# A change to a kernel

A Trainium2 kernel in raw Bass. Each change is traced through the code before it is run; then its result is given, and at the end why.

## The inputs

From the reference program:

~~~python
kernel_name = 'mk_decoder_preln_d1_seqx_r4_24f6f0'
~~~

The reference program's inputs, by name, type and shape:

~~~text
x: float32 [2, 1024, 256]
ctx_1024: float32 [2, 77, 256]
L0_attn_qkv_w: float32 [256, 768]
L0_attn_qkv_b: float32 [768]
L0_attn_out_w: float32 [256, 256]
L0_attn_out_b: float32 [256]
L0_attn_g_attn: float32 [256]
L0_attn_b_attn: float32 [256]
L0_attn_g1: float32 [256]
L0_attn_b1: float32 [256]
L0_attn_g2: float32 [256]
L0_attn_b2: float32 [256]
L0_attn_w_ctx: float32 [256, 256]
L0_attn_w_x: float32 [256, 256]
L0_attn_b_inl: float32 [256]
L0_attn_ff_w1: float32 [256, 1024]
L0_attn_ff_b1: float32 [1024]
L0_attn_ff_w2: float32 [1024, 256]
L0_attn_ff_b2: float32 [256]
L0_xattn_Wq: float32 [256, 256]
L0_xattn_bq: float32 [256]
L0_xattn_Wk: float32 [256, 256]
L0_xattn_bk: float32 [256]
L0_xattn_Wv: float32 [256, 256]
L0_xattn_bv: float32 [256]
L0_xattn_Wo: float32 [256, 256]
L0_xattn_bo: float32 [256]
L0_ffn_W_in: float32 [2040, 256]
L0_ffn_b_in: float32 [2040]
L0_ffn_W_out: float32 [256, 2040]
~~~

## The kernel

This version passes the check below. Parts that the changes do not touch are left out, as marked.

~~~python
from contextlib import ExitStack
import concourse.bass as bass
from concourse import mybir
F32 = mybir.dt.float32
F32R = mybir.dt.float32r
BF16 = mybir.dt.bfloat16
ALU = mybir.AluOpType
ACT = mybir.ActivationFunctionType
AX_X = mybir.AxisListType.X
P = 128
BATCH, SEQ, D = 2, 1024, 256
TOK = BATCH * SEQ
KT = D // P
CH = 512
NCH = TOK // CH
# ... lines 16 to 18 left out
CTXP = 78
FF = 1024
FT = FF // P
NITER, DT = 8, 0.1
WPIECE = (KT * FF + FT * D) // NITER
# ... lines 24 to 27 left out
WT = 2 * P * KT + 2 * D
XQUADS = BATCH * KT * 2
XROWS = 3 * 2 * HD
CK = BATCH * CTXP
# ... lines 32 to 36 left out
for _name, _n in [("bqk", 4), ("g_attn", 2), ("b_attn", 2), ("bo", 2), ("g1", 2), ("b1", 2), ("binl", 2),
                  ("g2", 2), ("b2", 2), ("ffb1", FT), ("ffb2", 2), ("xbq", 2), ("xbk", 2), ("xbo", 2),
# ... lines 39 to 42 left out
QUADS = HT // 4
ITS = KT * BATCH
def layer(nc, a, out_t):
    r3 = nc.dram_tensor("r3", (ITS, HT, SEQ), F32).ap()
    xr3 = nc.dram_tensor("xr3", (BATCH * KT, HT, SEQ), F32).ap()
    ctx = ExitStack()
    with ctx:
        def sb(name, shape, dt=F32, stack=ctx):
            return stack.enter_context(nc.sbuf_tensor(name, shape, dt))
# ... lines 52 to 55 left out
        def sem(name):
            return ctx.enter_context(nc.semaphore(name))
        psum = ctx.enter_context(nc.psum_tensor("psum", [P, 8, CH], F32))
        pflat = psum[:].rearrange("p b n -> p (b n)")
        def bank(i, n=CH):
            return psum[:, i, 0:n]
# ... lines 62 to 69 left out
        vbias = sb("vbias", [P, D])
        b1_scaled = sb("b1_scaled", [P, KT])
        res = sb("res", [P, KT, TOK])
        nrm, nrm_lo = with_low("nrm", [P, KT, TOK])
        stage = sb("stage", [P, QUADS, SEQ])
# ... lines 75 to 82 left out
        w3 = sb("w3", [P, KT, 3 * D], F32, s_w3)
        def v_(name, i=0, rows=P):
            at = VEC[name][0] + i
            return vec[0:rows, at:at + 1]
# ... lines 87 to 105 left out
        wx4 = sb("wx4", [P, KT, 4 * D])
        sel = sb("sel", [P, 2 * P], BF16)
        xk2 = sb("xk2", [P, 2, KT, 4, CK], F32R)
        xvq = sb("xvq", [P, BATCH, KT * P // HD, 32])
        xsums = sb("xsums", [P, BATCH * KT, SEQ // HD])
        xrecip = sb("xrecip", [P, BATCH * KT, SEQ // HD])
# ... lines 112 to 121 left out
        ctx_t = early[:, 0, 0:KT * CK].rearrange("p (k n) -> p k n", k=KT)
        xk_hi = early[:, 0, KT * CK:2 * KT * CK].rearrange("p (k n) -> p k n", k=KT)
        xk_lo = early[:, 0, 2 * KT * CK:3 * KT * CK].rearrange("p (k n) -> p k n", k=KT)
        xvbias = early[:, 1, 0:D]
        sel_f = early[:, 1, D:2 * D]
        wx01 = early[:, 1, 2 * D:4 * D].rearrange("p (k n) -> p k n", k=KT)
# ... lines 128 to 136 left out
        xq_b = [None] * BATCH
# ... lines 138 to 153 left out
        quot_b = [sb(f"quot_b{b}", [P, 2, KT, SEQ], F32, s_late) for b in range(BATCH)]
# ... lines 155 to 160 left out
        wff, wff_lo = with_low("wff", [P, KT * FF + FT * D])
        wff_hi = sb("wff_hi", [P, KT * FF + FT * D])
        tree_hi = sb("tree_hi", [P, 2, KT, CH])
        xk_raw = stage[:].rearrange("p h n -> p (h n)")[:, 0:KT * 4 * CK]\
# ... lines 165 to 171 left out
        class Norm:
            total, mean, d_ready, sq, sqs, var, sd, rs, bc = [
                sem(f"ln_{s}") for s in ("total", "mean", "d_ready", "sq", "sqs", "var", "sd", "rs", "bc")]
            def __init__(self, at, src, ready, per, d, bank, signals, gain=None, plus=0,
                         scratch=scratch):
                self.src, self.ready, self.per, self.plus, self.d = src, ready, per, plus, d
                self.bank, self.gain, self.scratch = bank, gain, scratch
                self.at = at * NCH
                self.out, self.scaled, self.hi = [sem(f"ln{at + 1}_{n}") if n in signals else None
                                                  for n in ("out", "scaled", "hi")]
            def square(self, c):
                return self.scratch[:, :, c % 2 * CH:(c % 2 + 1) * CH]
            def sum_of(self, what, c):
                return self.scratch[:, what, (2 + c % 2) * CH:(3 + c % 2) * CH]
        res1, res2, res4, res5 = sem("res1"), sem("res2"), sem("res4"), sem("res5")
# ... lines 187 to 193 stand in the diff
            sem(n) for n in ("rs2", "r1sq", "v2", "sd2", "xl_ready", "b1_set")]
        qk_ps, qk_hi, qk_raw, qk_lo, v_ps, v_done, keys_one = [
            sem(n) for n in ("qk_ps", "qk_hi", "qk_raw", "qk_lo", "v_ps", "v_done", "keys_one")]
        mx_ps, mx_free, mx_row, mx_turned, mx_neg = [
            sem(n) for n in ("mx_ps", "mx_free", "mx_row", "mx_turned", "mx_neg")]
# ... lines 199 to 202 left out
        num_in = [[sem(f"num_in{b}{i}") for i in range(2)] for b in range(BATCH)]
        rec, rec_st = sem("rec"), sem("rec_st")
        den_in = [sem(f"den_in{b}") for b in range(BATCH)]
        xq_ps, xq_hi_s, xq_free, xk_ps, xk_hi_s, xk_free, xv_ps, xv_done = [
            sem(n) for n in ("xq_ps", "xq_hi_s", "xq_free", "xk_ps", "xk_hi_s", "xk_free", "xv_ps", "xv_done")]
# ... lines 208 to 214 left out
        y_ready, z_ps, u_ready, lag_ready, c_ps, c_ready, z_set = [
            sem(n) for n in ("y_ready", "z_ps", "u_ready", "lag_ready", "c_ps", "c_ready", "z_set")]
# ... lines 217 to 269 left out
        def skewed(*stages, chunks=NCH):
            for step in range(chunks + max(lag for _, lag in stages)):
                for stage, lag in stages:
                    if 0 <= step - lag < chunks:
                        stage(step - lag)
# ... lines 275 to 293 left out
        by_batch = [range(b * NCH // BATCH, (b + 1) * NCH // BATCH) for b in range(BATCH)]
# ... lines 295 to 298 left out
        UNITS = 2 * NCH
        def unit_at(u):
            return slice((u // 2) * CH, (u // 2 + 1) * CH)
        def state(n):
            return (nrm, act_u)[n % 2]
        def ff1_bank(m):
            return (2, 3, 0, 1)[m % 4]
        def piece(i):
            return slice(i * WPIECE, (i + 1) * WPIECE)
        def pieces_in(n):
# ... lines 309 to 314 stand in the diff
            return xq_b[c // 2][:, part, m, c % 2 * CH:(c % 2 + 1) * CH]
        def xq_bank(c):
            return (6, 7, 7, 7)[c]
        def slot_of(n, i):
# ... lines 319 to 346 left out
        def _(sp):
            for c in range(NCH):
                if c == 1:
                    sp.wait_ge(c_in, 16 * 4)
                sp.dma_start(nrm[:, :, c * CH:(c + 1) * CH], a["xT"][:, :, c * CH:(c + 1) * CH]).then_inc(x_in[c], 16)
# ... lines 352 to 377 left out
            def pack_self(n):
                b, m, qd = place(n)
                sp.wait_ge(o_done, 2 * n + 2)
                sp.dma_start(sums[64 * qd:64 * qd + 64, 2 * b + m, :], stage[HD:P:32, qd, :]).then_inc(sum_in[qd], 16)
                for h in range(4):
                    sp.dma_start(nrm[64 * qd + HD * h:64 * qd + HD * h + HD, m, b * SEQ:(b + 1) * SEQ],
                                 stage[32 * h:32 * h + HD, qd, :]).then_inc(num_in[b][qd], 16)
# ... lines 385 to 425 left out
            for t, n in ((wx4[:], "wx4"), (ctx_t, "ctxT"), (sel_f, "sel"), (xvbias, "xvbias")):
# ... lines 427 to 430 left out
            for r in range(3):
                for pair in range(4):
                    rows = slice(32 * pair, 32 * pair + 32)
                    sp.dma_start(xk_raw[32 * r:32 * r + 32, :, pair, :], (xk_lo if r == 1 else xk_hi)[rows])\
# ... lines 435 to 456 left out
            def pack_values(n):
                b, m, qd = cross(n)
                sp.wait_ge(xo_done, 2 * n + 2)
                for h in range(4):
                    sp.dma_start(quot_b[b][64 * qd + HD * h:64 * qd + HD * h + HD, 0, m, :],
                                 stage[32 * h:32 * h + HD, qd, :]).then_inc(xnum_in[qd], 16)
# ... lines 463 to 492 left out
            for c in range(NCH):
                sp.wait_ge(tree_out, c + 2)
                sp.dma_start(out_t[:, :, c * CH:(c + 1) * CH], res[:, :, c * CH:(c + 1) * CH]).then_inc(out_st, 16)
            sp.wait_ge(out_st, 16 * NCH)
        @block.gpsimd
        def _(pool):
# ... lines 499 to 546 left out
            pool.tensor_scalar(wx01[:], w3[:, :, 2 * D:3 * D], DT * DT, None, ALU.mult).then_inc(wx01_ready, 1)
# ... lines 548 to 559 left out
            for c in range(NCH):
                pool.wait_ge(ln3.d_ready, 2 * (ln3.at + c) + 2)
                for m in range(KT):
                    pool.tensor_tensor(res[:, m, cols_of(c)], res[:, m, cols_of(c)], x0[:, m, cols_of(c)], ALU.add)\
                        .then_inc(x0_added, 1)
            pool.wait_ge(xk_hi_s, KT)
            pool.wait_ge(c_ps, UNITS)
            for h in range(P // HD):
                ins = pool.tensor_scalar(kbd[:, h, :].rearrange("p (k n) -> p k n", k=KT), xk_hi, v_("hmask", h),
# ... lines 569 to 572 left out
            for j in range(2):
                ins = pool.tensor_scalar(xk2[0:XROWS + 2, j].rearrange("p m s n -> p (m s) n"),
                                         xk_raw[0:XROWS + 2].rearrange("p m s n -> p (m s) n"),
                                         v_("jmask", j, XROWS + 2), None, ALU.mult)
            ins.then_inc(xkeys, 1)
            pool.wait_ge(xkeys, 2)
            def pack_sums(n):
                b, m, qd = cross(n)
                pool.wait_ge(xo_done, 2 * n + 2)
                pool.dma_start(xsums[64 * qd:64 * qd + 64, 2 * b + m, :], stage[HD:P:32, qd, :]).then_inc(xsum_in[qd], 16)
# ... lines 583 to 607 left out
        def _(act):
# ... lines 609 to 612 left out
            def square(L):
                def chunk(c):
                    act.wait_ge(L.d_ready, 2 * (L.at + c) + 2)
                    if L.at + c >= 2:
                        act.wait_ge(L.sqs, L.at + c - 1)
                    act.activation(L.square(c), L.d[:, :, cols_of(c)], ACT.Square).then_inc(L.sq, 1)
                return chunk
            def deviation(L):
                def chunk(c):
                    act.wait_ge(L.var, L.at + c + 1)
                    if L.at + c >= 2:
                        act.wait_ge(L.rs, L.at + c - 1)
                    act.activation(sd[:, c % 2, 0, :], bank(L.bank(c), TPC), ACT.Sqrt, bias=v_("eps"))\
                        .then_inc(L.sd, 1)
                return chunk
            def second_deviation(c):
                act.wait_ge(v2, c + 1)
                act.activation(sd[:, c % 2, 1, :], sd[:, c % 2, 1, :], ACT.Sqrt, bias=v_("eps")).then_inc(sd2, 1)
            def first_bias(c):
                for k in range(KT):
                    act.wait_ge(ln1.scaled, 2 * c + k + 1)
                    act.activation(nrm[:, k, cols_of(c)], nrm[:, k, cols_of(c)], ACT.Identity, bias=v_("b_attn", k))\
                        .then_inc(ln1.out, 1)
            def qk_high(c, t):
# ... lines 637 to 641 left out
                act.activation(nat_hi[:, t, at].bitcast(F32R), qk_bank(c, t), ACT.Identity, bias=v_("bqk", t))\
                    .then_inc(qk_hi, 1)
                act.activation(nat_lo[:, t, at].bitcast(F32), qk_bank(c, t), ACT.Identity, bias=v_("bqk", t))\
# ... lines 645 to 651 left out
            square(ln1)(0)
            deviation(ln1)(0)
            square(ln1)(1)
            second_deviation(0)
            deviation(ln1)(1)
            second_deviation(1)
            first_bias(0)
            square(ln1)(2)
            qk_high(0, 2)
            first_bias(1)
            deviation(ln1)(2)
            qk_high(0, 0)
            square(ln1)(3)
# ... lines 665 to 668 left out
            deviation(ln1)(3)
# ... lines 670 to 677 left out
            def read_out(n, c):
# ... lines 679 to 684 left out
                act.activation(stage[:, qd, c * CH:(c + 1) * CH], bank(4), ACT.Copy).then_inc(o_done, 1)
            for n in range(XQUADS):
                for s, (c, kt, q0, diag, first, last) in enumerate(self_steps):
                    g = n * SSTEPS + s
                    for p in range(2):
                        act.wait_ge(st_ps, 2 * g + p + 1)
                        act.activation(prob[:, s % 2, p, :, q0:CH], psum[:, 2 * p:2 * p + 2, q0:CH], ACT.Exp, scale=SCALE)\
# ... lines 692 to 698 left out
                if n == 4:
                    act.wait_ge(qk_ps, len(QK_TILES))
                    for i, w in enumerate(("wo", "wctx", "wx")):
                        act.dma_start(w3[:, :, i * D:(i + 1) * D], a[w]).then_inc(w_out3, 16)
            read_out(XQUADS - 1, 1)
            def attention_out(c):
                for m in range(KT):
                    act.wait_ge(op_ps, 2 * c + m + 1)
                    act.activation(attn_o[:, m, cols_of(c)], bank(2 * (c % 2) + m), ACT.Identity, bias=v_("bo", m))\
                        .then_inc(ctx_ready, 1)
            def first_state(c):
                for k in range(KT):
                    act.wait_ge(b1_set, 1)
                    act.wait_ge(ln2.scaled, 2 * c + k + 1)
                    act.activation(nrm[:, k, cols_of(c)], nrm[:, k, cols_of(c)], ACT.Identity,
                                   bias=b1_scaled[:, k:k + 1], scale=1 / (DT * DT)).then_inc(y_ready, 1)
            def context_term(c):
                act.wait_ge(c_ps, 2 * c + 2)
                act.wait_ge(res1, c + 1)
                for m in range(KT):
                    act.activation(attn_o[:, m, cols_of(c)], bank(2 * c + m), ACT.Identity, bias=v_("binl", m))\
                        .then_inc(c_ready, 1)
            skewed((first_state, 5), (context_term, 6), (deviation(ln2), 3), (square(ln2), 2), (attention_out, 0))
            def drive(n, u):
                act.wait_ge(z_ps, UNITS * n + 2 * (u // 2) + 2)
                if n > 0:
                    act.wait_ge(lag_ready, UNITS * (n - 1) + u + 1)
                if n == 0:
                    act.activation(state(n + 1)[:, u % 2, unit_at(u)], bank(u), ACT.Tanh, bias=v_("binl", u % 2))\
                        .then_inc(u_ready, 1)
                else:
                    act.activation(state(n + 1)[:, u % 2, unit_at(u)], bank(u), ACT.Tanh).then_inc(u_ready, 1)
            def set_context(n, u):
                act.wait_ge(u_ready, UNITS * n + u + 1)
                act.activation(bank(u), attn_o[:, u % 2, unit_at(u)], ACT.Copy).then_inc(z_set, 1)
            for n in range(NITER):
                for c in range(NCH):
                    for u in (2 * c, 2 * c + 1):
                        drive(n, u)
                    if n < NITER - 1:
                        for u in (2 * c, 2 * c + 1):
                            set_context(n, u)
                    if n == NITER - 1 and c == 2:
                        square(ln3)(0)
                if n == 0:
                    act.wait_ge(wff_in, 16)
                for i in pieces_in(n):
                    act.activation(rounded(wff_hi[:, piece(i)]), wff[:, piece(i)], ACT.Copy).then_inc(wff_h, 1)
            def third_high(c):
                for k in range(KT):
                    act.wait_ge(ln3.scaled, 2 * c + k + 1)
# ... lines 750 to 767 stand in the diff
                act.activation(rounded(xq_part(c, m, 0)), bank(xq_bank(c)), ACT.Identity, bias=v_("xbq", m))\
                    .then_inc(xq_hi_s, 1)
            for c in range(NCH):
                norm, nc = norm_beside(c)
                for m in range(FT + 1):
                    if m < FT:
                        act.wait_ge(ff1_ps, FT * c + m + 1)
                        if m == 0:
                            act.wait_ge(ff2_ps, c + 1)
                        act.activation(hid[:, m, :], bank(ff1_bank(m)), ACT.Gelu, bias=v_("ffb1", m)).then_inc(gelu, 1)
# ... lines 778 to 784 stand in the diff
                deviation(norm)(nc)
                if c == 2:
                    xq_high(0, 0)
                    xq_high(0, 1)
# ... lines 789 to 798 stand in the diff
                    if g >= 2:
                        act.wait_ge(xpv_ps, g - 1)
                    act.activation(xprob[0:CTX, g % 2, p, :, :], psum[0:CTX, 2 * p:2 * p + 2, :], ACT.Exp, scale=SCALE)\
                        .then_inc(xprob_ready, 1)
            def cross_out(g):
# ... lines 804 to 808 left out
                act.activation(stage[:, n % 2, g % 2 * CH:(g % 2 + 1) * CH], bank(4), ACT.Copy).then_inc(xo_done, 1)
            xq_high(2, 0)
            for g in range(2 * XQUADS):
# ... lines 812 to 816 left out
                if g == 1:
                    square(ln4)(3)
                if g == 2:
                    deviation(ln4)(3)
                if g in (4, 5):
                    xq_high(3, g - 4)
                if g in (13, 14):
                    square(ln5)(g - 13)
            deviation(ln5)(0)
            cross_out(2 * XQUADS - 1)
            deviation(ln5)(1)
            def tree_high(c):
# ... lines 829 to 831 left out
                act.activation(rounded(tree_hi[:, c % 2]), nrm[:, :, cols_of(c)], ACT.Copy).then_inc(ln5.hi, 1)
# ... lines 833 to 848 left out
            def last_norm(g):
                if g == 6:
                    square(ln5)(2)
                if g == 8:
                    deviation(ln5)(2)
                if g == 11:
                    tree_high(2)
                if g == 12:
                    square(ln5)(3)
                if g == 14:
                    deviation(ln5)(3)
# ... lines 860 to 863 left out
        def _(dve):
            def total(L):
                def chunk(c):
                    dve.wait_ge(*((x_in[c], 16) if L.ready is None else (L.ready, L.per * (c + 1) + L.plus)))
                    if L.at + c >= 2:
                        dve.wait_ge(L.mean, L.at + c - 1)
                    dve.tensor_tensor(L.sum_of(0, c), L.src[:, 0, cols_of(c)], L.src[:, 1, cols_of(c)], ALU.add)\
                        .then_inc(L.total, 1)
                return chunk
            def center(L):
                def chunk(c):
                    dve.wait_ge(L.mean, L.at + c + 1)
                    for k in range(KT):
                        dve.tensor_tensor(L.d[:, k, cols_of(c)], L.src[:, k, cols_of(c)], bank(L.bank(c)), ALU.subtract)\
                            .then_inc(L.d_ready, 1)
                return chunk
            def total_squares(L):
                def chunk(c):
                    dve.wait_ge(L.sq, L.at + c + 1)
                    if L.at + c >= 2:
                        dve.wait_ge(L.var, L.at + c - 1)
                    dve.tensor_tensor(L.sum_of(1, c), L.square(c)[:, 0], L.square(c)[:, 1], ALU.add).then_inc(L.sqs, 1)
                return chunk
            def invert(L):
                def chunk(c):
                    dve.wait_ge(L.sd, L.at + c + 1)
                    if L.at + c >= 2:
                        dve.wait_ge(L.bc, L.at + c - 1)
                    dve.reciprocal(rs[:, c % 2, 0, :], sd[:, c % 2, 0, :]).then_inc(L.rs, 1)
                return chunk
            def scale(L):
                def chunk(c):
                    dve.wait_ge(L.bc, L.at + c + 1)
                    for k in range(KT):
                        at, r = nrm[:, k, cols_of(c)], bank(L.bank(c))
                        if L.gain:
                            dve.scalar_tensor_tensor(at, at, v_(L.gain, k), r, ALU.mult, ALU.mult).then_inc(L.scaled, 1)
                        else:
                            dve.tensor_tensor(at, at, r, ALU.mult).then_inc(L.out, 1)
                return chunk
# ... lines 904 to 919 left out
            def scale_twice(c):
                dve.wait_ge(ln1.bc, c + 1)
                for k in range(KT):
                    at = res[:, k, cols_of(c)]
                    dve.tensor_tensor(at, at, bank(ln1.bank(c)), ALU.mult).then_inc(rs2, 1)
                dve.wait_ge(rs2, 2 * c + 2)
                for k in range(KT):
                    dve.scalar_tensor_tensor(nrm[:, k, cols_of(c)], res[:, k, cols_of(c)], v_("g_attn", k), bank(4),
                                             ALU.mult, ALU.mult).then_inc(ln1.scaled, 1)
# ... lines 929 to 951 left out
            def normalize(c):
# ... lines 953 to 956 left out
                num = nrm[:, :, cols_of(c)]
                dve.tensor_tensor(num, num, den[:, KT * b:KT * b + KT, at], ALU.mult).then_inc(attn_ready, 1)
            total(ln1)(0)
            center(ln1)(0)
            total(ln1)(1)
            total_squares(ln1)(0)
            center(ln1)(1)
            invert_first(0)
            total_squares(ln1)(1)
            invert_second(0)
            invert_first(1)
            total(ln1)(2)
            scale_twice(0)
            invert_second(1)
            center(ln1)(2)
            scale_twice(1)
            total_squares(ln1)(2)
            total(ln1)(3)
            invert_first(2)
            center(ln1)(3)
            dve.wait_ge(consts, 1)
            for u in range(SUNITS):
                maximum(0, u)
                if u == 1:
                    invert_second(2)
                    total_squares(ln1)(3)
# ... lines 983 to 1012 left out
            def add_attention(c):
                dve.wait_ge(ctx_ready, 2 * c + 2)
                at = cols_of(c)
                dve.tensor_tensor(res[:, :, at], attn_o[:, :, at], res[:, :, at], ALU.add).then_inc(res1, 1)
            skewed((normalize_late, 0), (scale(ln2), 5), (invert(ln2), 4), (total_squares(ln2), 3), (center(ln2), 2),
                   (add_attention, 1), (total(ln2), 1))
            def add_state(c):
                for m in range(KT):
                    dve.wait_ge(y_ready, UNITS * NITER + 2 * c + m + 1)
                    at = res[:, m, cols_of(c)]
                    dve.scalar_tensor_tensor(at, nrm[:, m, cols_of(c)], DT * DT, at, ALU.mult, ALU.add).then_inc(res2, 1)
            def third_low(c):
                for k in range(KT):
                    dve.wait_ge(ln3.hi, 2 * c + k + 1)
                    dve.scalar_tensor_tensor(rounded(nrm_lo[:, k, cols_of(c)]), nrm[:, k, cols_of(c)], v_("b2", k),
                                             nrm_hi[:, c, k, :], ALU.add, ALU.subtract).then_inc(ln3.out, 1)
            def advance(n, u):
                now, nxt = state(n)[:, u % 2, unit_at(u)], state(n + 1)[:, u % 2, unit_at(u)]
                dve.wait_ge(u_ready, UNITS * n + u + 1)
                if n == 0:
                    dve.scalar_tensor_tensor(nxt, now, 1 - DT * DT, nxt, ALU.mult, ALU.add).then_inc(y_ready, 1)
                else:
                    dve.wait_ge(lag_ready, UNITS * (n - 1) + u + 1)
                    dve.scalar_tensor_tensor(nxt, lag[:, u % 2, unit_at(u)], DT - 1, nxt, ALU.mult, ALU.add)\
                        .then_inc(y_ready, 1)
            def look_back(n, u):
                dve.wait_ge(y_ready, UNITS * (n + 1) + u + 1)
                dve.scalar_tensor_tensor(lag[:, u % 2, unit_at(u)], state(n + 1)[:, u % 2, unit_at(u)],
                                         -(2 - DT - DT * DT) / (1 - DT), state(n)[:, u % 2, unit_at(u)],
                                         ALU.mult, ALU.add).then_inc(lag_ready, 1)
            def split_low(i):
                dve.wait_ge(wff_h, i + 1)
# ... lines 1045 to 1053 stand in the diff
                    dve.wait_ge(zeros_set, 5)
                    dve.tensor_tensor(xvq[0:CTX, b, :, 0:HD], bank(6 + b, D)[0:CTX].rearrange("p (h d) -> p h d", d=HD),
                                      xvbias[0:CTX, :].rearrange("p (h d) -> p h d", d=HD), ALU.add).then_inc(xv_done, 1)
            for n in range(NITER - 1):
                for c in range(NCH):
# ... lines 1059 to 1064 left out
            last = NITER - 1
            for c in range(NCH):
                if c == 2:
                    center(ln3)(0)
                if c == 3:
                    total_squares(ln3)(0)
                for u in (2 * c, 2 * c + 1):
                    advance(last, u)
                if c < 2:
                    add_state(c)
                    total(ln3)(c)
            center(ln3)(1)
            invert(ln3)(0)
# ... lines 1078 to 1088 stand in the diff
                dve.scalar_tensor_tensor(rounded(xq_part(c, m, 1)), bank(xq_bank(c)), v_("xbq", m),
                                         xq_part(c, m, 0), ALU.add, ALU.subtract).then_inc(xq_free, 1)
            def cross_max(n, i):
                at = slot_of(n, i)
                dve.wait_ge(xmx_ps, at + 1)
                dve.tensor_reduce(xrow_max[:, n % 2, :].rearrange("q (j p i) -> q p j i", j=2, p=2)[:, :, :, i],
                                  bank(slot_bank(at), 4 * CTXP).rearrange("q (p j k) -> q p j k", p=2, j=2),
# ... lines 1096 to 1100 left out
                    dve.wait_ge(xq2_in[(n - 2) % 3], q_loaded(n - 2))
                dve.tensor_scalar(neg_max[:, n % 2, :], bank(slot_bank(at), P)[0:32], -1.0, None, ALU.mult)\
                    .then_inc(xmx_free, 1)
            for c in range(NCH):
                norm, nc = norm_beside(c)
# ... lines 1106 to 1120 stand in the diff
                invert(norm)(nc)
# ... lines 1122 to 1135 stand in the diff
                if c == 3:
                    for i in range(8):
                        cross_max(0, i)
                    cross_max(1, 0)
                    cross_neg(0)
# ... lines 1141 to 1144 left out
                for m in range(KT):
                    at = res[:, m, cols_of(c)]
                    dve.scalar_tensor_tensor(at, bank(4 + m), v_("ffb2", m), at, ALU.add, ALU.add).then_inc(res4, 1)
            def add_cross(c, m):
                dve.wait_ge(xo_ps, 2 * c + m + 1)
                at = res[:, m, cols_of(c)]
                dve.scalar_tensor_tensor(at, bank(xo_bank(c, m)), v_("xbo", m), at, ALU.add, ALU.add).then_inc(res5, 1)
# ... lines 1152 to 1162 left out
            def tree_low(c):
                dve.wait_ge(ln5.hi, c + 1)
                at = cols_of(c)
                dve.tensor_tensor(rounded(nrm_lo[:, :, at]), nrm[:, :, at], tree_hi[:, c % 2], ALU.subtract)\
                    .then_inc(ln5.scaled, 1)
            cross_neg(1)
            total(ln4)(3)
            xq_low(2, 0)
            for g in range(2 * XQUADS):
# ... lines 1172 to 1174 left out
                if g == 4:
                    scale(ln4)(3)
# ... lines 1177 to 1181 left out
                if g == 1:
                    center(ln4)(3)
                if g == 2:
                    total_squares(ln4)(3)
                if g == 3:
                    invert(ln4)(3)
# ... lines 1188 to 1196 left out
                if g == 12:
                    normalize_cross(1)
                    add_cross(0, 1)
                    total(ln5)(0)
                    add_cross(1, 0)
                if g == 13:
                    center(ln5)(0)
                    add_cross(1, 1)
                    total(ln5)(1)
                if g == 14:
                    total_squares(ln5)(0)
                    center(ln5)(1)
                if g == 15:
                    total_squares(ln5)(1)
            invert(ln5)(0)
            scale(ln5)(0)
            tree_low(0)
            invert(ln5)(1)
            scale(ln5)(1)
# ... lines 1216 to 1225 left out
            def mask(st):
# ... lines 1227 to 1230 left out
                dve.scalar_tensor_tensor(masked[:, st.buf], psum[:, 4:6, :], 0.0, silu[:, st.buf],
# ... lines 1232 to 1235 left out
            def add_out(st):
# ... lines 1237 to 1239 left out
                dve.tensor_tensor(res[:, :, st.at], psum[:, 6:8, :], res[:, :, st.at], ALU.add).then_inc(tree_out, 1)
            def last_norm(g):
# ... lines 1242 to 1247 left out
                if g == 4:
                    add_cross(3, 0)
                    total(ln5)(2)
                if g == 5:
                    add_cross(3, 1)
                    total(ln5)(3)
                if g == 6:
                    center(ln5)(2)
                if g == 7:
                    total_squares(ln5)(2)
                if g == 9:
                    invert(ln5)(2)
                if g == 10:
                    scale(ln5)(2)
                if g == 11:
                    tree_low(2)
                if g == 12:
                    center(ln5)(3)
                if g == 13:
                    total_squares(ln5)(3)
                if g == 15:
                    invert(ln5)(3)
                if g == 16:
                    scale(ln5)(3)
# ... lines 1272 to 1275 left out
        def _(pe):
            pe.wait_ge(c_in, 64)
            def mean(L):
                def chunk(c):
                    pe.wait_ge(L.total, L.at + c + 1)
                    pe.matmul(bank(L.bank(c)), mean_w[:], L.sum_of(0, c), start=True, stop=True).then_inc(L.mean, 1)
                return chunk
            def variance(L):
                def chunk(c):
                    pe.wait_ge(L.sqs, L.at + c + 1)
                    for t in range(TPC):
                        mm = pe.matmul(bank(L.bank(c))[:, t:t + 1], L.sum_of(1, c)[:, t * P:(t + 1) * P],
                                       mean_w[:, 0:1], start=True, stop=True)
                    mm.then_inc(L.var, 1)
                return chunk
            def spread_out(L):
                def chunk(c):
                    pe.wait_ge(L.rs, L.at + c + 1)
                    if L is ln1 and c >= 1:
                        pe.wait_ge(L.scaled, 2 * c)
                    for i in range(2 if L is ln1 else 1):
                        for t in range(TPC):
                            mm = pe.matmul(bank((L.bank(c), 4)[i])[:, t * P:(t + 1) * P],
                                           rs[:, c % 2, i, t:t + 1].to_broadcast([P, P]), ident[:],
                                           start=True, stop=True)
                    mm.then_inc(L.bc, 1)
                return chunk
            def qk_projection(c, t):
# ... lines 1304 to 1310 left out
                for k in range(KT):
                    mm = pe.matmul(qk_bank(c, t), w3[:, k, t * P:(t + 1) * P], nrm[:, k, cols_of(c)],
                                   start=k == 0, stop=k == 1)
                mm.then_inc(qk_ps, 1)
            def values_of(u):
# ... lines 1316 to 1318 left out
                for t in range(2):
                    for k in range(KT):
                        at = (2 * u + t) * P
                        mm = pe.matmul(bank(2 + u % 2)[:, t * D:(t + 1) * D], nrm[:, k, at:at + P],
                                       w3[:, k, 2 * D:3 * D], start=k == 0, stop=k == 1)
# ... lines 1324 to 1362 left out
            def weigh(n, s):
# ... lines 1364 to 1373 left out
                for h in range(4):
                    mm = pe.matmul(psum[32 * h:32 * h + 32, 4, q0:CH], vq[:, qd, kt, h, :],
# ... lines 1376 to 1383 left out
            mean(ln1)(0)
            mean(ln1)(1)
            variance(ln1)(0)
            variance(ln1)(1)
            spread_out(ln1)(0)
            mean(ln1)(2)
            spread_out(ln1)(1)
            qk_projection(0, 2)
            qk_projection(0, 0)
            variance(ln1)(2)
            qk_projection(0, 3)
            mean(ln1)(3)
# ... lines 1396 to 1400 left out
            spread_out(ln1)(2)
            variance(ln1)(3)
# ... lines 1403 to 1406 left out
            for u in range(6, SUNITS):
                unit(0, u)
                if u == 9:
                    spread_out(ln1)(3)
# ... lines 1411 to 1450 left out
            def context_part(c):
                if c < 2:
                    pe.wait_ge(ctx_ready, 2 * c + 6)
                else:
                    pe.wait_ge(ln2.scaled, 2 * (c + 1))
                for m in range(KT):
                    for k in range(KT):
                        mm = pe.matmul(bank(2 * c + m), w3[:, k, D + m * P:D + (m + 1) * P], attn_o[:, k, cols_of(c)],
                                       start=k == 0, stop=k == 1)
                    mm.then_inc(c_ps, 1)
            skewed((project(w3, 0, nrm, attn_ready, 1, op_ps, lambda c: 2 * (c % 2), ctx_ready), 0),
                   (spread_out(ln2), 4), (variance(ln2), 3), (mean(ln2), 1), (context_part, 5))
            pe.wait_ge(wx01_ready, 1)
            def xq_projection(c, m):
                pe.wait_ge(ln4.out, 2 * c + 2)
                pe.wait_ge(xq_free, 2 * c + m)
                for k in range(KT):
                    mm = pe.matmul(bank(xq_bank(c)), wx4[:, k, m * P:(m + 1) * P], nrm[:, k, cols_of(c)],
                                   start=k == 0, stop=k == 1)
                mm.then_inc(xq_ps, 1)
            def cross_unit(n, i):
# ... lines 1472 to 1479 left out
                pe.matmul(bank(slot_bank(at), 4 * CTXP).rearrange("q (h k) -> q h k", h=4),
                          rounded(xq_b[b][:, 0, m, i * P:(i + 1) * P]),
                          kbd[:, 4 * qd:4 * qd + 4, m * CK + b * CTXP:m * CK + (b + 1) * CTXP],
# ... lines 1483 to 1487 left out
            def cross_scores(g, p):
# ... lines 1489 to 1494 left out
                for j in range(2):
                    mm = pe.matmul(psum[0:CTX, 2 * p + j, :], xk2[0:XROWS + 2, j, m, 2 * qd + p, b * CTXP:b * CTXP + CTX],
                                   xq2[0:XROWS + 2, n % 3, p, s * CH:(s + 1) * CH], start=True, stop=True)
                mm.then_inc(xst_ps, 1)
            def cross_weigh(g):
# ... lines 1500 to 1504 left out
                for h in range(4):
                    mm = pe.matmul(psum[32 * h:32 * h + 32, 4, :], xvq[0:CTX, b, 8 * m + 4 * qd + h, :],
                                   xprob[0:CTX, g % 2, h // 2, h % 2, :], start=True, stop=True)
                mm.then_inc(xpv_ps, 1)
            def cross_project(c, m):
# ... lines 1510 to 1512 left out
                for k in range(KT):
                    mm = pe.matmul(bank(xo_bank(c, m)), wx4[:, k, 3 * D + m * P:3 * D + (m + 1) * P],
                                   quot_b[c // 2][:, 0, k, c % 2 * CH:(c % 2 + 1) * CH], start=k == 0, stop=k == 1)
                mm.then_inc(xo_ps, 1)
            def advance(n, c):
                pe.wait_ge(y_ready, UNITS * n + 2 * c + 2)
                if n == 0:
                    pe.wait_ge(c_ready, 2 * c + 2)
                else:
                    pe.wait_ge(z_set, UNITS * (n - 1) + 2 * c + 2)
                for m in range(KT):
                    for k in range(KT):
                        mm = pe.matmul(bank(2 * c + m), wx01[:, k, m * P:(m + 1) * P], state(n)[:, k, cols_of(c)],
                                       start=False, stop=k == 1, skip_group_check=True)
                    mm.then_inc(z_ps, 1)
# ... lines 1528 to 1552 stand in the diff
                        cross_unit(0, i)
                if k == 4:
                    cross_unit(0, 6)
                    cross_unit(0, 7)
                    cross_unit(1, 0)
# ... lines 1558 to 1560 left out
                    for i in {5: (1, 2), 6: (3, 4, 5), 7: (6, 7)}[k]:
                        cross_unit(1, i)
            pe.wait_ge(wff_l, NITER)
            for c in range(NCH):
                norm, nc = norm_beside(c)
# ... lines 1566 to 1573 stand in the diff
                                   nrm_lo[:, k, cols_of(c)], k == 0, k == KT - 1)
# ... lines 1575 to 1586 stand in the diff
                    for m in range(KT):
# ... lines 1588 to 1605 stand in the diff
            for g in range(2 * XQUADS):
                n, s = g // 2, g % 2
                if s == 0:
                    pe.wait_ge(xq2_in[n % 3], q_loaded(n))
                    if 2 <= n + 1 < XQUADS:
# ... lines 1611 to 1625 left out
                if g == 1:
                    pe.wait_ge(xq_free, 6)
                    mean(ln4)(3)
                if g == 2:
                    variance(ln4)(3)
                if g == 3:
                    spread_out(ln4)(3)
# ... lines 1633 to 1643 left out
                if g == 13:
                    mean(ln5)(0)
                    pe.wait_ge(res5, 2)
                    cross_project(1, 1)
                if g == 14:
                    variance(ln5)(0)
                    pe.wait_ge(res5, 3)
                    mean(ln5)(1)
                if g == 15:
                    variance(ln5)(1)
            cross_weigh(2 * XQUADS - 1)
            spread_out(ln5)(0)
            spread_out(ln5)(1)
            pe.wait_ge(xkeys, 1)
            def logits(st):
                if st.tree == 0:
                    pe.wait_ge(ln5.scaled, st.chunk + 1)
                if st.chunk == 0:
                    pe.wait_ge(wt_l, st.tree + 1)
                hi, lo = hi_of(st.tree), lo_of(st.tree)
                for half in range(2):
                    if 2 * st.g + half >= 3:
                        pe.wait_ge(silu_ready, 2 * st.g + half - 2)
                    for k in range(KT):
                        o = k * 2 * P + half * P
                        mm = three(pe, bank(logit_bank(st.g, half)), hi[:, o:o + P], lo[:, o:o + P],
# ... lines 1670 to 1682 left out
            def outputs(st):
# ... lines 1684 to 1686 left out
                hi, lo = hi_of(st.tree), lo_of(st.tree)
                for m in range(KT):
                    for half in range(2):
                        o = 2 * P * KT + half * D + m * P
                        mm = three(pe, bank(6 + m), hi[:, o:o + P], lo[:, o:o + P],
# ... lines 1692 to 1694 left out
            def last_norm(g):
# ... lines 1696 to 1703 left out
                if g == 6:
                    pe.wait_ge(res5, 2 * NCH)
                    mean(ln5)(2)
                if g == 8:
                    variance(ln5)(2)
                if g == 10:
                    spread_out(ln5)(2)
                if g == 12:
                    pe.wait_ge(ln5.out, 6)
                    mean(ln5)(3)
                if g == 14:
                    variance(ln5)(3)
                if g == 16:
                    spread_out(ln5)(3)
            tree_steps(logits, counts, outputs, last_norm)
INS = ["xT", "vec", "ident", "causal", "mean_w", "wqkv", "vbias", "wo", "wctx", "wx", "wff", "wx4", "wt", "wtb",
       "sel", "ctxT", "xvbias"]
def kernel(**inp):
# ... lines 1722 to 1741 left out
    vec = {"bqk": cols(qkv_b[:2 * D]), "bo": cols(f[A + "out_b"]), "binl": cols(f[A + "b_inl"]),
           "ffb1": cols(f[A + "ff_b1"]), "ffb2": cols(f[A + "ff_b2"]), "xbq": cols(f[X + "bq"]),
           "xbk": cols(f[X + "bk"]), "xbo": cols(f[X + "bo"]),
# ... lines 1745 to 1748 left out
    for n in ("g_attn", "b_attn", "g1", "b1", "g2", "b2"):
        vec[n] = cols(f[A + n])
    win = f[T + "W_in"].reshape(TREES, NODES, KT, P).transpose(0, 3, 2, 1)
    wout = f[T + "W_out"].T.reshape(TREES, NODES, D)
# ... lines 1753 to 1757 left out
    wt[:, :INNER, 2 * P * KT:2 * P * KT + D], wt[:, :, 2 * P * KT + D:WT] = wout[:, :INNER], wout[:, INNER:]
    context = np.concatenate([f["ctx_1024"], f["ctx_1024"][:, -1:]], 1).reshape(BATCH * CTXP, D)
    q, k = np.arange(P)[:, None], np.arange(P)[None]
    arrays = {
        "xT": tiles(f["x"].reshape(TOK, D).T),
# ... lines 1763 to 1765 left out
        "mean_w": np.full((P, P), 1.0 / D, np.float32),
        "wqkv": tiles(f[A + "qkv_w"]),
        "vbias": np.tile(qkv_b[None, 2 * D:], (P, 1)),
        "wo": tiles(f[A + "out_w"]), "wctx": tiles(f[A + "w_ctx"]), "wx": tiles(f[A + "w_x"]),
        "wff": np.concatenate([tiles(f[A + n]).reshape(P, -1) for n in ("ff_w1", "ff_w2")], 1),
        "wx4": np.concatenate([tiles(f[X + n].T) for n in ("Wq", "Wk", "Wv", "Wo")], 2),
# ... lines 1772 to 1783 left out
    return np.ascontiguousarray(r.results[0]["out_t"].transpose(2, 1, 0).reshape(BATCH, SEQ, D))
~~~

## The check

Each version is built for the chip and then run in the instruction-level simulator with its race detector on. The run must end, and the outputs must be finite and agree with the reference within bounds. A version can fail by a data race, a semaphore race, a deadlock, NaN or inf, wrong values, a read of memory that it has not written, or a refusal by the build. The simulator fills memory that was never written with NaN and refuses most reads of bytes that still belong to an earlier tile.

## Change 1, to the kernel above

~~~diff
--- before.py
+++ after.py
@@ -187,7 +187,7 @@
         ln1 = Norm(0, nrm, None, 0, res, lambda c: c, ("out", "scaled"))
         ln2 = Norm(1, res, res1, 1, nrm, lambda c: (5, 6, 4, 7)[c], ("scaled",), "g1",
                    scratch=scratch2)
-        ln3 = Norm(2, res, res2, 2, nrm, lambda c: (0, 1, 6, 7)[c], ("out", "scaled", "hi"), "g2")
+        ln3 = Norm(2, res, res2, 2, nrm, lambda c: (0, 5, 6, 7)[c], ("out", "scaled", "hi"), "g2")
         ln4 = Norm(3, res, res4, 2, nrm, lambda c: 6 + c % 2, ("out",), plus=2)
         ln5 = Norm(4, res, res5, 2, nrm, lambda c: (7, 5, 3, 3)[c], ("out", "scaled", "hi"))
         rs2, r1sq, v2, sd2, xl_ready, b1_set = [
@@ -309,6 +309,8 @@
             return range(n, min(n + 1, NITER - 1)) if n != NITER - 2 else range(NITER - 2, NITER)
         def norm_beside(c):
             return (ln3, 2) if c == 0 else (ln4, c - 1)
+        def context_bank(m):
+            return psum[:, 4, m * D:m * D + BATCH * CTXP]
         def cross(n):
             return n // 4, n // 2 % 2, n % 2
         def xq_part(c, m, part):
@@ -750,18 +752,17 @@
                     act.activation(rounded(nrm_hi[:, c, k, :]), nrm[:, k, cols_of(c)], ACT.Identity,
                                    bias=v_("b2", k)).then_inc(ln3.hi, 1)
             def context_keys():
+                act.wait_ge(xk_ps, KT)
                 for m in range(KT):
-                    act.wait_ge(xk_ps, m + 1)
-                    act.activation(xk_hi[:, m, :].bitcast(F32R), bank(4 + m, BATCH * CTXP), ACT.Identity,
+                    act.activation(xk_hi[:, m, :].bitcast(F32R), context_bank(m), ACT.Identity,
                                    bias=v_("xbk", m)).then_inc(xk_hi_s, 1)
             deviation(ln3)(0)
             square(ln3)(1)
             third_high(0)
-            deviation(ln3)(1)
-            third_high(1)
             context_keys()
             act.sem_inc(gelu, 4)
             act.sem_inc(ff2_ps, 1)
+            deviation(ln3)(1)
             def xq_high(c, m):
                 act.wait_ge(xq_ps, 2 * c + m + 1)
                 act.wait_ge(x0_added, 2 * NCH)
@@ -778,7 +779,11 @@
                     if m > 0:
                         act.wait_ge(gelu, FT * c + m + 4)
                         act.activation(rounded(hid_hi[:, m - 1, :]), hid[:, m - 1, :], ACT.Copy).then_inc(hid_h, 1)
-                    if m == 3:
+                    if m == 4 and c == 0:
+                        third_high(1)
+                    if m == 3 and c == 1:
+                        third_high(3)
+                    if m == (5, 5, 3, 3)[c]:
                         square(norm)(nc)
                     if m == 5 and c == 3:
                         xq_high(1, 0)
@@ -789,10 +794,9 @@
                 if c == 3:
                     xq_high(1, 1)
                 if c == 0:
+                    square(ln3)(3)
                     third_high(2)
-                    square(ln3)(3)
                     deviation(ln3)(3)
-                    third_high(3)
             def cross_exp(g):
                 for p in range(2):
                     act.wait_ge(xst_ps, 2 * g + p + 1)
@@ -1045,9 +1049,9 @@
                 dve.tensor_tensor(rounded(wff_lo[:, piece(i)]), wff[:, piece(i)], wff_hi[:, piece(i)], ALU.subtract)\
                     .then_inc(wff_l, 1)
             def context_values():
+                dve.wait_ge(xk_hi_s, KT)
                 for m in range(KT):
-                    dve.wait_ge(xk_hi_s, m + 1)
-                    dve.scalar_tensor_tensor(xk_lo[:, m, :].bitcast(F32R), bank(4 + m, BATCH * CTXP), v_("xbk", m),
+                    dve.scalar_tensor_tensor(xk_lo[:, m, :].bitcast(F32R), context_bank(m), v_("xbk", m),
                                              xk_hi[:, m, :], ALU.add, ALU.subtract).then_inc(xk_free, 1)
                 for b in range(BATCH):
                     dve.wait_ge(xv_ps, b + 1)
@@ -1078,11 +1082,8 @@
             scale(ln3)(0)
             total_squares(ln3)(1)
             third_low(0)
-            invert(ln3)(1)
-            scale(ln3)(1)
             dve.wait_ge(w_late, 16 * 4)
             context_values()
-            third_low(1)
             dve.sem_inc(res4, 2)
             def xq_low(c, m):
                 dve.wait_ge(xq_hi_s, 2 * c + m + 1)
@@ -1106,15 +1107,20 @@
                 if c == 0:
                     add_state(2)
                 total(norm)(nc)
-                if c == 1:
-                    third_low(3)
+                if c == 0:
+                    invert(ln3)(1)
+                    add_state(3)
+                    total(ln3)(3)
+                    scale(ln3)(1)
                 for m in range(FT):
                     dve.wait_ge(hid_h, FT * c + m + 1)
                     dve.tensor_tensor(rounded(hid_lo[:, m, :]), hid[:, m, :], hid_hi[:, m, :], ALU.subtract)\
                         .then_inc(hid_l, 1)
-                    if m == 1:
+                    if m == (2, 2, 1, 1)[c]:
                         center(norm)(nc)
-                    if m == 4:
+                    if m == 3 and c < 2:
+                        third_low((1, 3)[c])
+                    if m == (5, 5, 4, 4)[c]:
                         total_squares(norm)(nc)
                     if m == 5 and c == 3:
                         xq_low(1, 0)
@@ -1122,14 +1128,13 @@
                 if c == 3:
                     xq_low(1, 1)
                 if c == 0:
-                    add_state(3)
-                    total(ln3)(3)
+                    center(ln3)(3)
                 scale(norm)(nc)
                 if c == 0:
-                    center(ln3)(3)
+                    total_squares(ln3)(3)
                     third_low(2)
-                    for stage in (total_squares, invert, scale):
-                        stage(ln3)(3)
+                    invert(ln3)(3)
+                    scale(ln3)(3)
                 if c == 2:
                     xq_low(0, 0)
                     xq_low(0, 1)
@@ -1528,25 +1533,24 @@
             for n in range(NITER):
                 for c in range(NCH):
                     advance(n, c)
-                    if n == NITER - 1 and c >= 2:
-                        mean(ln3)(c - 2)
+                    if n == NITER - 1 and c == 2:
+                        mean(ln3)(0)
+            pe.wait_ge(u_ready, UNITS * NITER - 2)
+            mean(ln3)(1)
             variance(ln3)(0)
             pe.wait_ge(w_late, 16 * 4)
-            pe.wait_ge(u_ready, UNITS * NITER - 2)
             for m in range(KT):
                 for k in range(KT):
-                    mm = pe.matmul(bank(4 + m, BATCH * CTXP), wx4[:, k, D + m * P:D + (m + 1) * P], ctx_t[:, k, :],
+                    mm = pe.matmul(context_bank(m), wx4[:, k, D + m * P:D + (m + 1) * P], ctx_t[:, k, :],
                                    start=k == 0, stop=k == 1)
                 mm.then_inc(xk_ps, 1)
             spread_out(ln3)(0)
-            variance(ln3)(1)
             pe.wait_ge(u_ready, UNITS * NITER)
             for b in range(BATCH):
                 for k in range(KT):
                     mm = pe.matmul(bank(6 + b, D)[0:CTX], ctx_t[:, k, b * CTXP:b * CTXP + CTX], wx4[:, k, 2 * D:3 * D],
                                    start=k == 0, stop=k == 1)
                 mm.then_inc(xv_ps, 1)
-            spread_out(ln3)(1)
             def beside_last(k):
                 if k in (2, 3):
                     for i in range(3 * k - 6, 3 * k - 3):
@@ -1566,8 +1570,6 @@
                 pe.wait_ge(ln3.out, 2 * c + 2)
                 for m in range(FT):
                     pe.wait_ge(gelu, FT * c + m + 1)
-                    if c == 0 and m == 3:
-                        pe.wait_ge(ln3.scaled, 4)
                     for k in range(KT):
                         at = slice(k * FF + m * P, k * FF + (m + 1) * P)
                         mm = three(pe, bank(ff1_bank(m)), wff_hi[:, at], wff_lo[:, at], nrm_hi[:, c, k, :],
@@ -1575,12 +1577,17 @@
                     mm.then_inc(ff1_ps, 1)
                     if m == 3 and c == 3:
                         xq_projection(1, 0)
-                    if m == 1:
+                    if c == 0 and m == 0:
+                        variance(ln3)(1)
+                    if c == 0 and m == 2:
+                        spread_out(ln3)(1)
+                    if m == (4, 3, 1, 1)[c]:
                         if c == 0:
                             pe.wait_ge(xv_done, 2)
                         mean(norm)(nc)
                 if c == 0:
                     pe.wait_ge(xk_free, 2)
+                    pe.wait_ge(ln3.scaled, 4)
                 pe.wait_ge(res4, 2 * c + 2)
                 for k in range(FT):
                     pe.wait_ge(hid_l, FT * c + k + 1)
@@ -1588,18 +1595,20 @@
                         at = slice(KT * FF + k * D + m * P, KT * FF + k * D + (m + 1) * P)
                         mm = three(pe, bank(4 + m), wff_hi[:, at], wff_lo[:, at], hid_hi[:, k, :], hid_lo[:, k, :],
                                    k == 0, k == FT - 1)
-                    if k == 0:
+                    if c == 0 and k == 0:
+                        mean(ln3)(3)
+                    if k == (1, 1, 0, 0)[c]:
                         variance(norm)(nc)
                     if k == 1 and c == 3:
                         xq_projection(1, 1)
-                    if k == 2:
+                    if k == (3, 3, 2, 2)[c]:
                         spread_out(norm)(nc)
                     if c == 2 and k in (3, 5):
                         xq_projection(0, (k - 3) // 2)
                     if c == 3:
                         beside_last(k)
-                    if c == 0 and k in (3, 5, 7):
-                        (mean, variance, spread_out)[(k - 3) // 2](ln3)(3)
+                    if c == 0 and k in (5, 7):
+                        (variance, spread_out)[(k - 5) // 2](ln3)(3)
                 mm.then_inc(ff2_ps, 1)
             xq_projection(2, 0)
             cross_turn(1)
~~~

### Trace

1. Hunks in order.
- ln3 bank map: chunk 1 moves from bank 1 to bank 5.
- New `context_bank(m)`: bank 4, columns 0-155 and 256-411.
- ACT prologue: `context_keys` waits `xk_ps` 2 once and reads bank 4. `third_high(1)` leaves, and `deviation(ln3)(1)` follows the two `sem_inc`.
- ACT FF loop: `third_high(1)` at c=0 m=4, `third_high(3)` at c=1 m=3, `square` at m=(5,5,3,3).
- ACT tail of c=0: `square(ln3)(3)`, `third_high(2)`, `deviation(ln3)(3)`.
- DVE `context_values`: waits `xk_hi_s` 2 once.
- DVE prologue: `invert`, `scale` and `third_low` of chunk 1 leave.
- DVE FF loop: these, plus `add_state(3)` and `total(ln3)(3)`, are placed at c=0. `center` goes to m=(2,2,1,1), `third_low(1)` and `third_low(3)` to m=3, `total_squares` to (5,5,4,4). The c=0 tail is reordered.
- PE end of the state loop: `mean(ln3)(1)` goes after the `u_ready` 62 wait. Context products go to bank 4. `variance(1)` and `spread_out(1)` leave.
- PE ff1: the `ln3.scaled` 4 wait leaves. `variance(1)` after m=0, `spread_out(1)` after m=2, `mean(norm)` at (4,3,1,1). The `scaled` 4 wait now stands before ff2.
- PE ff2: `mean(ln3)(3)` after k=0, variance at (1,1,0,0), spread at (3,3,2,2), chunk 3's variance and spread at k=5 and 7.

2. Is bank 5 free for `mean(ln3)(1)`? Its last reader is `drive(7,5)`. `pe.wait_ge(u_ready, UNITS * NITER - 2)` is 62 = 56+6, so units 0-5 are done. The same wait frees bank 4. For `mean(ln3)(0)` on bank 0, the chain `total` 9 <- `add_state(0)` <- `advance(last,0)` <- `u_ready` covers `drive(7,0)`. Both banks are ordered.

3. Do two products in one bank destroy each other? For m=1, `start=k == 0` clears the flags of all bank 4. The Trainium skill's PSUM page says bits are cleared, not data, and the harm falls on a group still open. Group m=0 has had its k=1 matmul already, so its data stays. Columns end at 256+156=412, under 512, and the shape 156 matches `xk_hi[:, m, :]`.

4. Can PE write bank 4 while ACT reads, or ACT and DVE read it together? ACT waits `xk_ps` 2, reached when both products are complete. DVE waits `xk_hi_s` 2, after both ACT reads. The next PE write to bank 4 is ff2, behind `pe.wait_ge(xk_free, 2)`. This is exactly what the old per-m waits would not have given; the new waits close it.

5. Prologue progress. PE: `mean(1)` needs `total` 10, from DVE at c=1 of its last loop. `variance(0)` needs `sqs` 9. DVE does `center(0)` at c=2 on `mean` 9, which PE issues after `advance(7,2)`. ACT does `square(0)` after drives 4 and 5. DVE `total_squares(0)` runs at c=3, then `center(1)` needs `mean` 10, which PE gives on `u_ready` 62 without needing units 6 and 7. `invert(0)` <- `sd` 9 <- `var` 9. `scale(0)` needs `bc` 9, from PE after the context products. ACT `square(1)` needs `d_ready` 20, given by `center(1)`. `third_high(0)` then needs `scaled` 2, and `third_low(0)` needs `hi` 2. No cycle.

6. DVE then waits `xk_hi_s` 2 and `xv_ps` 1, 2. ACT reaches `context_keys` after `third_high(0)`. PE reaches the value products after `spread_out(0)` and `u_ready` 64. Both arrive without chunk 1's `variance`, `invert` or `scale`.

7. Does `deviation(ln3)(1)` block anything PE needs? It wants `var` 10, which PE issues after ff1 m=0. That matmul wants `ln3.out` 2 (`third_low(0)`) and `gelu` 1. The `sem_inc(gelu, 4)` stands ahead of the deviation, so PE proceeds. `variance(1)` wants `sqs` 10, issued by DVE before `third_low(0)`. `spread_out(1)` after m=2 wants `rs` 10 from `invert(1)`, which DVE runs after `add_state(2)` and `total(ln3)(2)`. `scale(1)` wants `bc` 10. All of this needs `gelu` at most 3, so no real Gelu.

8. ff1 banks 2, 3, 0, 1 without the removed wait: bank 1 no longer holds a norm, and its last reader is covered by `u_ready` 64. Bank 0 was read by `scale(0)`, ahead of `ln3.out` 2. Bank 5 is first overwritten by ff2, where `pe.wait_ge(ln3.scaled, 4)` now stands. `scaled` reaches 4 only with both halves of `scale(1)`. So the removed wait is moved with its hazard.

9. Early totals: `total(ln3)(2)` waits `mean` 9, `total(ln3)(3)` waits `mean` 10 and `res2` 8, which `add_state(3)` just above gives. Slot 1 of `sum_of(0,...)` was read by `mean(1)`, so 10 suffices. `add_state(3)` reads `nrm` chunk 3, `y_ready` 72, all advances done. `center(3)` overwrites that chunk only later. PE means stay ordered: (2) at ff1 m=4, (3) at ff2 k=0.

10. FF loop, c=0. DVE at m=2 wants `mean` 11, issued by PE at m=4 once `gelu` 5 and `xv_done` 2 hold; neither depends on DVE past m=2. ACT m=4 runs `third_high(1)` on `scaled` 4, already issued; DVE m=3 `third_low(1)` wants `hi` 4. ACT m=5 `square(2)` wants `d_ready` 22, from DVE m=2. DVE m=5 waits `hid_h` 6, which ACT m=6 gives after that square, then `total_squares(2)`.

11. ff2, c=0. k=0: `mean(3)` to bank 7, free by `xv_done` 2. k=1: `variance(2)` wants `sqs` 11, while DVE still needs only finished ff1 work. ACT `deviation(2)` follows, DVE `invert(2)`, then `center(3)` on `mean` 12. k=3: spread on `rs` 11, then DVE `scale(2)`. ACT `square(3)` on `d_ready` 24, then `third_high(2)` on `scaled` 6. DVE `total_squares(3)` on `sq` 12 releases PE k=5; `third_low(2)` needs `hi` 6, given before `deviation(3)`. `invert(3)` gives `rs` 12, PE k=7 gives `bc` 12, then `scale(3)`. Had ACT kept `third_high(2)` before `square(3)`, it would still progress; the new order does too.

12. Slot reuse: `sd` and `rs` for chunk 3 wait `rs` 10 and `bc` 10; `square(3)` waits `sqs` 10; `total_squares(3)` waits `var` 10. All name chunk 1, the same slot's last user.

13. c=1. `total(ln4)(0)` follows `scale(3)`. PE mean at m=3 needs `gelu` 12, all from c=0. DVE `center` at m=2 wants it; PE gets there independently. ACT m=3 `third_high(3)` has `scaled` 8; DVE m=3 `third_low(3)` gets `hi` 8. ACT square at m=5 precedes the `hid_h` 14 that DVE m=5 needs. PE k=1 variance and k=3 spread follow. `center(ln4)(0)` overwrites `nrm` chunk 0, whose readers are finished. For c=1, 2, 3, PE waits `ln3.out` 4, 6, 8, given by `third_low` in order 1, 2, 3. c=2 and 3 keep their old positions.

14. Chunk 2 and 3 values: Pool adds `x0` after each `d_ready` pair, and centers remain in order 2, 3, each after its total, so no mean includes `x0`. The lines guarding the FF addition into `res` are left out and unchanged, as are the aliases of `nrm_hi`; its moved writes only come later, before their reader.

15. Weighing. No cycle, unguarded bank or stale slot was found. The riskiest new access is the ln3 chunk-1 use of bank 5 beside ff1 and ahead of ff2; `pe.wait_ge(ln3.scaled, 4)` before ff2 closes it. The shared bank 4 is closed by the `xk_ps` and `xk_hi_s` waits for `KT`. The forecast is a pass, with residual risk in unprinted aliasing.

Verdict before the run: it passes the check (chance of passing: 88 in 100).

### Result

The version passed the check. It also gave the right result on a Trainium2 chip.

## Why change 1 passed

A near version failed with a data race:

~~~text
PsumBankConflict: PSUM bank conflict (core 0): DVE READ(psum) and the earlier Activation READ(psum) both use PSUM bank 4, partitions 0-31, and nothing orders them: the earlier instruction is Activation instruction #443 and engine DVE is only synchronized with Activation instructions through #442.
Prior Instruction I-1927 : ACT Activation wait:S[xk_ps]>=2 out=[dt.float32r@early_set+468:[[2048, 128], [1, 156]]] in=[dt.float32@psum_set+2304:[[4096, 128], [1, 156]], dt.float32@vec_set+33:[[47, 128], [1, 1]], 1, 0] func=ActivationFunctionType.Identity  update:S[xk_hi_s]++1
[cut]
~~~

From that version to this one:

~~~diff
--- before.py
+++ after.py
@@ -753,6 +753,6 @@
                                    bias=v_("b2", k)).then_inc(ln3.hi, 1)
             def context_keys():
+                act.wait_ge(xk_ps, KT)
                 for m in range(KT):
-                    act.wait_ge(xk_ps, m + 1)
                     act.activation(xk_hi[:, m, :].bitcast(F32R), context_bank(m), ACT.Identity,
                                    bias=v_("xbk", m)).then_inc(xk_hi_s, 1)
@@ -761,7 +761,7 @@
             third_high(0)
             context_keys()
-            deviation(ln3)(1)
             act.sem_inc(gelu, 4)
             act.sem_inc(ff2_ps, 1)
+            deviation(ln3)(1)
             def xq_high(c, m):
                 act.wait_ge(xq_ps, 2 * c + m + 1)
@@ -1050,6 +1050,6 @@
                     .then_inc(wff_l, 1)
             def context_values():
+                dve.wait_ge(xk_hi_s, KT)
                 for m in range(KT):
-                    dve.wait_ge(xk_hi_s, m + 1)
                     dve.scalar_tensor_tensor(xk_lo[:, m, :].bitcast(F32R), context_bank(m), v_("xbk", m),
                                              xk_hi[:, m, :], ALU.add, ALU.subtract).then_inc(xk_free, 1)
~~~

The easiest place to break is bank 4. `context_bank` puts both key products in it, where the old `bank(4 + m, ...)` used banks 4 and 5. ACT reads both products and DVE reads both again.

In the near version DVE waited `xk_hi_s` m + 1. Its first read could therefore run after one ACT read while ACT was still on m=1. The message names that pair: the ACT instruction waits `S[xk_ps]>=2` and reads `psum_set+2304`, which is 4·512 + 256, the second half of bank 4. DVE was synchronized only through #442, the likely m=0 read. The rule is in the message, and the Trainium skill's PSUM page agrees: two engines on one bank and quadrant collide, reads against reads included.

Here `dve.wait_ge(xk_hi_s, KT)` holds DVE until both ACT reads are done. `act.wait_ge(xk_ps, KT)` likewise keeps ACT off the bank while PE writes m=1. The next PE products in bank 4 wait for `xk_free` 2.

The near version also ran `deviation(ln3)(1)` ahead of `act.sem_inc(gelu, 4)`. That deviation needs `variance(ln3)(1)`, which PE issues after an ff1 group waiting for `gelu` 1. On the printed lines this is a likely deadlock; the message reports only the bank conflict, and this cycle by itself is not run.

The trace in hindsight. The forecast was right. Step 4 decided it: the `xk_hi_s` wait for `KT` separates ACT and DVE on bank 4, which is the fault the near version's message shows. Step 7 also closed the second risk, the `sem_inc` ahead of the deviation. Step 14 leans on left-out lines for the additions into `res` and the aliases of `nrm_hi`. The pass shows no fault from them in the simulator, and the chip run gave the right result.

To carry over. When products that two engines read are packed into one PSUM bank and quadrant, check that the waits cover every earlier access of the other engine to it, reads included, and that per-item waits have become waits for all items where nothing else orders those accesses.
